# A change to a kernel

A Trainium2 kernel in raw Bass. Each change is traced through the code before it is run; then its result is given, and at the end why.

## The inputs

From the reference program:

~~~python
kernel_name = 'mk_gnn_ffn_d1_gnn_r8_b2bea6'
~~~

The reference program's inputs, by name, type and shape:

~~~text
x: float32 [1250, 512]
src: int32 [20000]
dst: int32 [20000]
edge_attr_64: float32 [20000, 64]
L0_gnn_W1: float32 [1088, 512]
L0_gnn_b1: float32 [512]
L0_gnn_W2: float32 [512, 512]
L0_gnn_b2: float32 [512]
L0_gnn_W3: float32 [1024, 512]
L0_gnn_b3: float32 [512]
L0_gnn_W4: float32 [512, 512]
L0_gnn_b4: float32 [512]
L0_gnn_gamma: float32 [512]
L0_gnn_beta: float32 [512]
L0_ffn_gate_weight: float32 [16, 512]
L0_ffn_w1: float32 [16, 256, 512]
L0_ffn_w2: float32 [16, 512, 256]
~~~

## The kernel

This version passes the check below. Parts that the changes do not touch are left out, as marked.

~~~python
from contextlib import ExitStack
import concourse.bass as bass
from concourse import mybir
F32 = mybir.dt.float32
F32R = mybir.dt.float32r
I32 = mybir.dt.int32
ALU = mybir.AluOpType
ACT = mybir.ActivationFunctionType
AX_X = mybir.AxisListType.X
NODES, HID, EDGES, EDIM = 1250, 512, 20000, 64
EXPERTS, FFN = 16, 256
P = 128
NB = 125
NE = NB + 1
BLOCKS = NODES // NB
KC = HID // P
# ... lines 17 to 26 left out
ROUTE_TILES = (TOP_K * NODES + EXPERTS * (P - 1)) // P
# ... lines 28 to 40 left out
def f32(ap):
    return ap.bitcast(F32)
def need(eng, sem, n):
    if not isinstance(n, int) or n > 0:
        eng.wait_ge(sem, n)
def item(i, c, slots=2, unroll=None):
    unroll = unroll or slots
    return i * unroll + c, c % slots, i * (unroll // slots) + c // slots
def within(n, count):
    return not isinstance(n, int) or 0 <= n < count
def steps(eng, step, first, last, lo, hi, unroll=2):
    for s in range(first, lo):
        step(0, s)
    with eng.Fori(0, (hi - lo + 1) // unroll) as i:
        for a in range(unroll):
            step(i, lo + a)
    for s in range(hi + 1, last + 1):
        step(0, s)
def gnn_ffn_kernel(nc, x, src, dst, edge_attr, W1, b1, W2, b2, W3, b3, W4, b4, gamma, beta, gate_w, w1, w2, out):
    top = ExitStack()
    with top:
# ... lines 62 to 69 left out
        def sb(name, shape, dt, ctx=top):
            return ctx.enter_context(nc.sbuf_tensor(name, shape, dt))
        ident = sb("ident", [P, P], F32)
        ones = sb("ones", [P, P], F32)
# ... lines 74 to 102 left out
def prologue(nc, T):
    x, src, dst, edge_attr = T["x"], T["src"], T["dst"], T["edge_attr"]
    W1, W2 = T["W1"], T["W2"]
    ident, ones, minus_r, plus_r, bias_r = T["ident"], T["ones"], T["minus_r"], T["plus_r"], T["bias_r"]
# ... lines 107 to 109 left out
    w1_raw, w1h, w1l = T["w_raw"], T["w1h"], T["w1l"]
# ... lines 111 to 113 left out
    with ctx:
        def sb(name, shape, dt):
            return ctx.enter_context(nc.sbuf_tensor(name, shape, dt))
        def pb(name, shape, dt=F32):
# ... lines 118 to 126 left out
        w2_raw = x_raw[:, 0:KC, :]
# ... lines 128 to 161 left out
        ps_t = pb("ps_t", [P, 2, 512])
        ps_a = pb("ps_a", [P, 2, 512])
        ps_b = pb("ps_b", [P, 2, 512])
        ps_m = pb("ps_m", [P, 512])
# ... lines 166 to 168 left out
        S = {n: sem(n) for n in names}
# ... lines 170 to 179 left out
        def _(sp):
# ... lines 181 to 183 left out
            for k in range(0, 2 * KC, KC):
                sp.dma_start(w1_raw[:, k:k + KC, :], W1[k * P:(k + KC) * P, :].rearrange("(k p) n -> p k n", p=P)).then_inc(w1_in[k // KC], 16)
# ... lines 186 to 193 left out
            sp.dma_start(w2_raw, W2.rearrange("(k p) n -> p k n", p=P)).then_inc(S["w2_in"], 16)
            def step(i, c):
                t, k, _ = item(i, c - 1)
                if within(t, BLOCKS):
                    sp.wait_ge(S["a_out"], t + 1)
                    sp.dma_start(src_rows[bass.ds(t, 1)].rearrange("a p d -> (a p) d"), tabs[:, k, 0, :]).then_inc(a_stored[k], 16)
                    sp.wait_ge(S["b_out"], t + 1)
                    sp.dma_start(dst_rows[bass.ds(t, 1)].rearrange("a p d -> (a p) d"), tabs[:, k, 1, :]).then_inc(b_stored[k], 16)
# ... lines 202 to 206 left out
        def _(pool):
# ... lines 208 to 227 left out
            for k in range(KC + KC // 2, 2 * KC):
                pool.wait_ge(S["w1_hi"], k + 1)
                nc.gpsimd.tensor_tensor(w1l[:, k, :], w1_raw[:, k, :], f32(w1h[:, k, :]), ALU.subtract).then_inc(S["w1_dst_lo"], 1)
# ... lines 231 to 233 left out
            def grouped():
# ... lines 235 to 243 left out
                with pool.If(unsorted > 0):
                    pool.wait_ge(S["pos_ready"], 1)
                    ea_cols = edge_attr.rearrange("(p j) d -> j p d", p=EP)
                    with pool.Fori(0, EJ) as j:
                        pool.dma_start(ea_row[:], ea_cols[bass.ds(j, 1)].rearrange("a p d -> (a p) d")).then_inc(S["scat_in"], 16)
                        nc.gpsimd.tensor_copy(rec_row[:], rec_i[:, bass.ds(j, 1), :].rearrange("p a r -> p (a r)")).then_inc(S["row_ready"], 1)
                        nc.gpsimd.tensor_copy(pos_row[:], pos_i[:, bass.ds(j, 1)]).then_inc(S["row_ready"], 1)
# ... lines 251 to 262 left out
            def step(i, c):
                t, k, _ = item(i, c)
                if within(t, BLOCKS) and not first_tiles(t):
                    pool.wait_ge(S["xn_ready"], t + 1)
                    need(pool, S["xt_tr"], t - 1)
                    nc.gpsimd.tensor_copy(xn_op[0:NB, k, :], xn_all[:, bass.ds(t, 1), :].rearrange("p a d -> p (a d)")).then_inc(S["op_ready"], 1)
# ... lines 269 to 283 left out
        def _(act):
            for n, b in enumerate(("b1", "b2", "b3", "b4")):
                act.dma_start(bias_raw[:, n, :], T[b].rearrange("(a n) -> a n", a=1).to_broadcast([2, HID])).then_inc(S["bias_in"], 16)
# ... lines 287 to 291 left out
            nc.scalar.activation(rs[:, 1, :], rs[:, 0, :], ACT.Exp, scale=-0.5).then_inc(S["rstd_ready"], 1)
            def w1_hi(half):
                act.wait_ge(w1_in[half], 16)
                for k in range(half * KC, (half + 1) * KC):
                    nc.scalar.activation(w1h[:, k, :], w1_raw[:, k, :], ACT.Copy).then_inc(S["w1_hi"], 1)
            w1_hi(0)
            def step(i, c):
                t, k, _ = item(i, c)
                if within(t, BLOCKS):
                    act.wait_ge(S["xt_tr"], t + 1)
                    need(act, S["b_ready"], t - 1)
                    nc.scalar.activation(xTh[:, k, :], ps_t[:, k, 0:KC * NE], ACT.Copy).then_inc(S["xT_hi"], 1)
                if isinstance(i, int) and c == 0:
                    act.wait_ge(S["bias_in"], 64)
                    nc.scalar.activation(bias_hi[:, 0, :], bias_raw[:, 0, :], ACT.Copy).then_inc(S["bias_hi_ready"], 1)
                    w1_hi(1)
                if isinstance(i, int) and c == 1:
                    nc.scalar.activation(bias_hi[:, 1:, :], bias_raw[:, 1:, :], ACT.Copy).then_inc(S["bias_hi_ready"], 1)
                t, k, used = item(i, c - 1)
                if within(t, BLOCKS):
                    act.wait_ge(S["a_ready"], t + 1)
                    need(act, a_stored[k], used * 16)
                    nc.scalar.activation(tabs[:, k, 0, :], ps_a[0:NB, k, :], ACT.Copy).then_inc(S["a_out"], 1)
                if isinstance(i, int) and c == 3:
                    act.wait_ge(S["w2_in"], 16)
                    nc.scalar.activation(W2h[:], w2_raw, ACT.Copy).then_inc(S["edge_hi"], 1)
                    act.wait_ge(S["wc_in"], 32)
                    nc.scalar.activation(Wch[:], wc_raw[:], ACT.Copy).then_inc(S["edge_hi"], 1)
            steps(act, step, 0, BLOCKS, 4, BLOCKS - 1)
        @block.vector
        def _(dve):
# ... lines 323 to 336 left out
            def normalised(first, end):
                for t in range(first, end):
                    nc.vector.tensor_scalar(xn_all[:, t, :], x_raw[0:NB, t, :], mv[:, t, 0:1], rs[:, 2, t:t + 1], ALU.subtract, ALU.mult).then_inc(S["xn_ready"], 1)
            normalised(0, 2)
            dve.wait_ge(S["const"], 1)
            for t in range(2):
                nc.vector.tensor_scalar(xn_op[0:NB, t, :], x_raw[0:NB, t, :], mv[:, t, 0:1], rs[:, 2, t:t + 1], ALU.subtract, ALU.mult).then_inc(S["op_ready"], 1)
            c.inc(nc.vector.tensor_copy(plus_r[:], ones[0:2, :]))
            c.inc(nc.vector.tensor_scalar(minus_r[:], ones[0:2, :], -1.0, None, ALU.mult))
            for k in range(KC):
                dve.wait_ge(S["w1_hi"], k + 1)
                nc.vector.tensor_tensor(w1l[:, k, :], w1_raw[:, k, :], f32(w1h[:, k, :]), ALU.subtract).then_inc(S["w1_lo"], 1)
            def bias_rows(first, end, ready):
# ... lines 350 to 353 left out
                nc.vector.scalar_tensor_tensor(out=bias_r[:, first:end, :], in0=hi, scalar=row_is1[0:2, 0:1], in1=raw,
                                               op0=ALU.mult, op1=ALU.add).then_inc(S["bias_ready"], 1)
# ... lines 356 to 395 left out
            def places():
                unsorted = dve.value_load(flag_i[0:1, 0:1], min_val=0, max_val=EDGES)
                with dve.If(unsorted > 0):
# ... lines 399 to 403 left out
                    nc.vector.tensor_tensor(rank[:, 0:BLOCKS, :], rank[:, 1:BLOCKS + 1, :], rank[:, 0:BLOCKS, :], ALU.subtract).then_inc(S["rank_step"], 1)
                    nc.vector.tensor_tensor(below[:, 0:BLOCKS, :], below[:, 1:BLOCKS + 1, :], below[:, 0:BLOCKS, :], ALU.subtract).then_inc(S["rank_step"], 1)
# ... lines 406 to 410 left out
                    nc.vector.tensor_tensor(rank[:, 0:BLOCKS, :], rank[:, 0:BLOCKS, :], below[:, 0:BLOCKS, :], ALU.mult).then_inc(S["rank_step"], 1)
# ... lines 412 to 415 left out
            def step(i, c):
                t, k, _ = item(i, c)
                if within(t, BLOCKS):
                    dve.wait_ge(S["xT_hi"], t + 1)
                    nc.vector.tensor_tensor(xTl[:, k, :], ps_t[:, k, 0:KC * NE], f32(xTh[:, k, :]), ALU.subtract).then_inc(S["xT_lo"], 1)
                if isinstance(i, int) and c == 0:
                    bias_rows(0, 1, 1)
                    for w in range(KC, KC + KC // 2):
                        dve.wait_ge(S["w1_hi"], w + 1)
                        nc.vector.tensor_tensor(w1l[:, w, :], w1_raw[:, w, :], f32(w1h[:, w, :]), ALU.subtract).then_inc(S["w1_dst_lo"], 1)
# ... lines 426 to 432 left out
                t, k, used = item(i, c - 1)
# ... lines 434 to 447 left out
        def _(pe):
            pe.wait_ge(S["const"], 1)
            def step(i, c):
# ... lines 451 to 476 left out
                if isinstance(i, int) and c == 2:
                    pe.wait_ge(S["cnt_ready"], 1)
                    nc.tensor.matmul(ps_m[:, 0:BLOCKS + 2], ones[0:EP, :], row_cnt[:], start=True, stop=True)
                    nc.tensor.matmul(ps_m[0:EP, 64:64 + BLOCKS + 2], tri[:], row_cnt[:], start=True, stop=True).then_inc(S["cnt_sum"], 1)
# ... lines 481 to 483 left out
def edge_phase(nc, T):
# ... lines 485 to 490 left out
    with ctx:
        def sb(name, shape, dt=F32):
# ... lines 493 to 519 left out
        S = {n: sem("e_" + n) for n in names}
# ... lines 521 to 531 left out
        def _(sp):
            def step(i, c):
                q, k, used = pair(i, c + 4)
                if within(q, PAIRS):
# ... lines 536 to 538 left out
                    for j in range(2):
                        first = sp.value_load(start_i[0:1, bass.ds(q * 2 + j, 1)], min_val=0, max_val=EDGES)
                        sp.dma_start(idx_sl[:, k, j, :], idx_scr[bass.ds(first, P), :]).then_inc(idx_in[k], 16)
                        sp.dma_start(ea_sl[:, k, j, :], ea_scr[bass.ds(first, P), :]).then_inc(ea_in[k], 16)
# ... lines 543 to 547 left out
        def _(pool):
# ... lines 549 to 554 left out
            def step(i, c):
                b, kb, b_used = pair(i, c + 2)
                g, kg, used = pair(i, c + 3)
                def source_rows():
                    pool.wait_ge(idx_in[kg], used * 32 + 32)
                    need(pool, S["pre_ready"], g - 1)
                    carry(g, 0, S["src_free"])
                    for j in range(2):
                        pool.indirect_dma_start(out=gath[:, kg, j, :], out_offset=None, in_=src_table[:, :],
                                                in_offset=bass.IndirectOffsetOnAxis(ap=idx_sl[:, kg, j, 0:1], axis=0)).then_inc(src_gath[kg], 16)
# ... lines 565 to 574 left out
                if within(b, PAIRS):
# ... lines 576 to 580 left out
                    nc.gpsimd.tensor_tensor(ea_hl[:, kb, :, EDIM:2 * EDIM], ea_sl[:, kb], f32(ea_hl[:, kb, :, 0:EDIM]), ALU.subtract).then_inc(S["split"], 1)
# ... lines 582 to 584 left out
                if within(q, PAIRS):
                    pool.wait_ge(S["msg_hi_ready"], q + 1)
                    need(pool, S["sum_ps"], q - 1)
                    nc.gpsimd.tensor_tensor(msg_lo[:, k], act2[:, k], f32(msg_hi[:, k]), ALU.subtract).then_inc(S["msg_lo_ready"], 1)
                for w in of_step(pool_parts, i, c):
                    pool.wait_ge(S["w3_hi"], hi_order.index(w) + 1)
                    nc.gpsimd.tensor_tensor(w3l[:, w, :], w_raw[:, w, :], f32(w3h[:, w, :]), ALU.subtract).then_inc(S["w3_lo"], 1)
            steps(pool, step, FIRST, LAST, LO, HI, UNROLL)
        @block.scalar
        def _(act):
            nc.scalar.preload_act_table_set(EXP_LN_SET)
            def step(i, c):
# ... lines 597 to 600 left out
                if second:
                    act.wait_ge(S["lin2_ps"], q2 + 1)
                    need(act, S["msg_lo_ready"], q2 - 1)
                    nc.scalar.activation(act2[:, k2], ps_2[:, k2], ACT.Exp, scale=-1.0).then_inc(S["exp2"], 1)
                r, kr, _ = pair(i, c - 1)
                if within(r, PAIRS):
                    act.wait_ge(S["hT_ps"], r + 1)
                    need(act, S["lin2_ps"], r - 1)
                    nc.scalar.activation(hTh[:, kr], ps_h[:], ACT.Copy).then_inc(S["hT_hi"], 1)
# ... lines 610 to 615 left out
                if first:
                    act.wait_ge(S["sq1"], q + 1)
                    nc.scalar.activation(act1[:, k], act1[:, k], ACT.Ln, bias=half_col[:], scale=0.5).then_inc(S["ln1"], 1)
                if second:
                    act.wait_ge(S["sq2"], q2 + 1)
                    nc.scalar.activation(act2[:, k2], act2[:, k2], ACT.Ln, bias=half_col[:], scale=0.5).then_inc(S["ln2"], 1)
                if first:
                    act.wait_ge(S["ln1"], q + 1)
                    nc.scalar.activation(act1[:, k], act1[:, k], ACT.Exp, scale=-1.0).then_inc(S["quot1"], 1)
# ... lines 625 to 629 left out
                if second:
                    act.wait_ge(S["ln2"], q2 + 1)
                    nc.scalar.activation(act2[:, k2], act2[:, k2], ACT.Exp, scale=-1.0).then_inc(S["quot2"], 1)
                for w in of_step(act_parts, i, c):
                    act.wait_ge(S["w3_in"], 16)
                    nc.scalar.activation(w3h[:, w, :], w_raw[:, w, :], ACT.Copy).then_inc(S["w3_hi"], 1)
            steps(act, step, FIRST, LAST, LO, HI, UNROLL)
        @block.vector
        def _(dve):
            def lo_parts(i, c):
                for w in of_step(dve_parts, i, c):
                    dve.wait_ge(S["w3_hi"], hi_order.index(w) + 1)
                    nc.vector.tensor_tensor(w3l[:, w, :], w_raw[:, w, :], f32(w3h[:, w, :]), ALU.subtract).then_inc(S["w3_lo"], 1)
            def step(i, c):
# ... lines 644 to 646 left out
                n, kn, used = pair(i, c + 1)
# ... lines 648 to 654 left out
                if within(g, PAIRS):
                    dve.wait_ge(S["quot2"], g + 1)
                    nc.vector.scalar_tensor_tensor(out=act2[:, kg], in0=act2[:, kg], scalar=1.0, in1=ps_2[:, kg],
                                                   op0=ALU.subtract, op1=ALU.mult).then_inc(S["msg_ready"], 1)
# ... lines 659 to 667 left out
                if within(n, PAIRS):
                    dve.wait_ge(S["lin1_ps"], n + 1)
                    dve.wait_ge(both_gath[kn], used * 32 + 32)
# ... lines 671 to 673 left out
                if within(a, PAIRS):
                    rows = []
                    for j in range(2):
                        b = dve.value_load(block_i[0:1, bass.ds(a * 2 + j, 1)], min_val=0, max_val=BLOCKS - 1)
                        rows.append(agg[:, bass.ds(b, 1), :].rearrange("p a d -> p (a d)"))
                r, kr, _ = pair(i, c - 1)
                if within(r, PAIRS):
                    dve.wait_ge(S["hT_hi"], r + 1)
                    nc.vector.tensor_tensor(hTl[:, kr], ps_h[:], f32(hTh[:, kr]), ALU.subtract).then_inc(S["hT_lo"], 1)
                for j in range(2):
# ... lines 684 to 687 left out
                    if within(g, PAIRS):
                        dve.wait_ge(S["dst_ready"], g + 1)
                        nc.vector.tensor_scalar(onehot[:, kg, j, :], iota_n[:], dloc[:, bass.ds(g * 2 + j, 1)], None, ALU.is_equal).then_inc(S["onehot_ready"], 1)
                if first:
                    dve.wait_ge(S["quot1"], q + 1)
                    nc.vector.scalar_tensor_tensor(out=act1[:, k], in0=act1[:, k], scalar=1.0, in1=pre[:, k],
                                                   op0=ALU.subtract, op1=ALU.mult).then_inc(S["h_ready"], 1)
                l, kl, lused = pair(i, c + 2)
                if within(l, PAIRS):
                    dve.wait_ge(idx_in[kl], lused * 32 + 32)
                    nc.vector.tensor_tensor(dloc[:, bass.ds(l * 2, 2)], idx_sl[:, kl, :, 2], block_off[:, bass.ds(l * 2, 2)], ALU.subtract).then_inc(S["dst_ready"], 1)
# ... lines 699 to 701 left out
            steps(dve, step, FIRST, LAST, LO, HI, UNROLL)
        @block.tensor
        def _(pe):
            def step(i, c):
# ... lines 706 to 708 left out
                def lin2(j, d, part, weights, last=False):
                    return nc.tensor.matmul(ps_2[:, kr, j, :], part[:, kr, j, d * P:(d + 1) * P], weights[:, d, :], start=False, stop=last)
                if within(n, PAIRS):
                    pe.wait_ge(S["split"], n + 1)
# ... lines 713 to 756 left out
            steps(pe, step, FIRST, LAST, LO, HI, UNROLL)
# ... lines 758 to 760 left out
def node_phase(nc, T):
# ... lines 762 to 765 left out
    E = EXPERTS
    KK = 2 * KC
    ctx = ExitStack()
    with ctx:
        def sb(name, shape, dt=F32):
            return ctx.enter_context(nc.sbuf_tensor(name, shape, dt))
        def pb(name, shape):
            return ctx.enter_context(nc.psum_tensor(name, shape, F32))
# ... lines 774 to 800 left out
        names = ("cat_zeroed u_zeroed first_op w4_in w4_hi w4_lo gb_in zeroed op_ready cat_ps cat_hi cat_lo lin_ps bounded exp sq ln quot "
                 "u_ready uT_ps uT_hi uT_lo out_ps y_ready xb_ready x1_ready y_stats y_scaled x1_stats post_y post_x var_y rstd_y var_x rstd_x xl_ready x1_done xlT_ps xlT_hi xlT_lo gate_in gateT_ps gate_hi gate_lo lg_ps lg_out").split()
        S = {n: sem(n) for n in names}
# ... lines 804 to 810 left out
        def _(sp):
            sp.dma_start(gate[:], T["gate_w"]).then_inc(S["gate_in"], 16)
            sp.dma_start(w_raw[:, 0:KC, :], T["W4"].rearrange("(k p) n -> p k n", p=P)).then_inc(S["w4_in"], 16)
            sp.dma_start(gamma_b[:], T["gamma"].rearrange("(a n) -> a n", a=1).to_broadcast([NB, HID])).then_inc(S["gb_in"], 16)
            sp.dma_start(beta_b[:], T["beta"].rearrange("(a n) -> a n", a=1).to_broadcast([NB, HID])).then_inc(S["gb_in"], 16)
            x_rows = T["x"].rearrange("(i p) d -> i p d", p=NB)
            xl_rows = xl_scr.rearrange("(i p) d -> i p d", p=NB)
            def step(i, c):
                z, kz, _ = item(i, c - 3)
                if within(z, BLOCKS):
                    sp.wait_ge(S["xl_ready"], z + 1)
                    sp.dma_start(xl_rows[bass.ds(z, 1)].rearrange("a p d -> (a p) d"), xl_op[0:NB, kz, :]).then_inc(xl_stored[kz], 16)
                t, k, _ = item(i, c + 1)
                if within(t, BLOCKS):
                    need(sp, S["x1_done"], t - 1)
                    sp.dma_start(x_sl[:, k, :], x_rows[bass.ds(t, 1)].rearrange("a p d -> (a p) d")).then_inc(x_in[k], 16)
            steps(sp, step, FIRST, LAST, LO, HI)
# ... lines 828 to 830 left out
        def _(pool):
# ... lines 832 to 834 left out
            def step(i, c):
                t, k, _ = item(i, c + 1)
                if within(t, BLOCKS) and not first_tile(t):
                    need(pool, S["cat_ps"], t - 1)
                    nc.gpsimd.tensor_copy(cat_op[0:NB, k, 0:HID], xn_all[:, bass.ds(t, 1), :].rearrange("p a d -> p (a d)"))
                    nc.gpsimd.tensor_copy(cat_op[0:NB, k, HID:2 * HID], agg[:, bass.ds(t, 1), :].rearrange("p a d -> p (a d)")).then_inc(S["op_ready"], 1)
                p, kp, used = item(i, c - 1)
                if within(p, BLOCKS):
                    pool.wait_ge(S["gb_in"], 32)
                    pool.wait_ge(x_in[kp], used * 16 + 16)
                    nc.gpsimd.tensor_tensor(x_sl[:, kp, :], x_sl[:, kp, :], beta_b[:], ALU.add).then_inc(S["xb_ready"], 1)
            steps(pool, step, FIRST, LAST, LO, HI)
        @block.scalar
        def _(act):
            nc.scalar.preload_act_table_set(EXP_LN_SET)
            act.wait_ge(S["cat_zeroed"], 1)
            nc.scalar.activation(cat_op[0:NB, 0, 0:HID], xn_all[:, 0, :], ACT.Copy).then_inc(S["first_op"], 1)
            act.wait_ge(S["gateT_ps"], 1)
            nc.scalar.activation(gateT[:, :, 0, :], ps_x[:, 0:KC * E].rearrange("p (q e) -> p q e", e=E), ACT.Copy).then_inc(S["gate_hi"], 1)
            def rstd(n, t, var, ready):
# ... lines 855 to 857 left out
                nc.scalar.activation(rs[:, n, 1:2], rs[:, n, 0:1], ACT.Exp, scale=-0.5).then_inc(S[ready], 1)
            def step(i, c):
                p, kp, _ = item(i, c - 2)
                if within(p, BLOCKS):
                    rstd(0, p, "var_y", "rstd_y")
                v, kv, _ = item(i, c - 1)
                if within(v, BLOCKS):
                    act.wait_ge(S["uT_ps"], v + 1)
                    need(act, S["out_ps"], v - 1)
                    nc.scalar.activation(uTh[:, kv, :], ps_v[:, 0:KC * NE], ACT.Copy).then_inc(S["uT_hi"], 1)
                t, k, _ = item(i, c)
                n, kn, _ = item(i, c + 1)
                if within(n, BLOCKS):
                    act.wait_ge(S["cat_ps"], n + 1)
                    need(act, S["lin_ps"], n - 1)
                    nc.scalar.activation(catTh[:, kn, :].rearrange("p (a n) -> p a n", a=2), ps_c[:, :, 0:KC * NE], ACT.Copy).then_inc(S["cat_hi"], 1)
                if first_tile(n):
                    act.wait_ge(S["w4_in"], 16)
                    for q in range(KC):
                        nc.scalar.activation(w4h[:, q, :], w_raw[:, q, :], ACT.Copy).then_inc(S["w4_hi"], 1)
# ... lines 878 to 883 left out
                z, _, _ = item(i, c - 4)
                if within(z, BLOCKS):
                    act.wait_ge(S["xlT_ps"], z + 1)
                    need(act, S["lg_ps"], z)
                    nc.scalar.activation(xlTh[:], ps_x[:, 0:KC * NE], ACT.Copy).then_inc(S["xlT_hi"], 1)
                if within(t, BLOCKS):
                    act.wait_ge(S["sq"], t + 1)
                    nc.scalar.activation(u[0:NB, k, :], u[0:NB, k, :], ACT.Ln, bias=half_col[0:NB, :], scale=0.5).then_inc(S["ln"], 1)
                    act.wait_ge(S["ln"], t + 1)
                    nc.scalar.activation(u[0:NB, k, :], u[0:NB, k, :], ACT.Exp, scale=-1.0).then_inc(S["quot"], 1)
                if within(p, BLOCKS):
                    act.wait_ge(S["x1_ready"], p + 1)
                    nc.scalar.activation(x1_all[:, bass.ds(p, 1), :].rearrange("p a d -> p (a d)"), y[:, kp, :], ACT.Copy).then_inc(S["x1_done"], 1)
                    rstd(1, p, "var_x", "rstd_x")
            steps(act, step, FIRST, LAST, LO, HI)
        @block.vector
        def _(dve):
# ... lines 901 to 904 left out
            nc.vector.tensor_tensor(gateT[:, :, 1, :], ps_x[:, 0:KC * E].rearrange("p (q e) -> p q e", e=E), f32(gateT[:, :, 0, :]), ALU.subtract).then_inc(S["gate_lo"], 1)
# ... lines 906 to 910 left out
            def step(i, c):
# ... lines 912 to 914 left out
                def newton(n, t, ready, name):
                    dve.wait_ge(S[ready], t * 2 + 2)
                    link(name, t * NEWTON + 1, nc.vector.tensor_tensor(rs[:, n, 2:3], rs[:, n, 1:2], rs[:, n, 1:2], ALU.mult))
                    link(name, t * NEWTON + 2, nc.vector.scalar_tensor_tensor(out=rs[:, n, 3:4], in0=mv[:, n, 1:2], scalar=EPS, in1=rs[:, n, 2:3],
                                                                              op0=ALU.add, op1=ALU.mult))
                    link(name, t * NEWTON + 3, nc.vector.tensor_scalar(rs[:, n, 4:5], rs[:, n, 3:4], -0.5, 1.5, ALU.mult, ALU.add))
                    link(name, t * NEWTON + 4, nc.vector.tensor_tensor(rs[:, n, 2:3], rs[:, n, 1:2], rs[:, n, 4:5], ALU.mult))
                def xl_lo():
                    w, _, _ = item(i, c - 4)
                    if within(w, BLOCKS):
                        dve.wait_ge(S["xlT_hi"], w + 1)
                        nc.vector.tensor_tensor(xlTl[:], ps_x[:, 0:KC * NE], f32(xlTh[:]), ALU.subtract).then_inc(S["xlT_lo"], 1)
                p, kp, _ = item(i, c - 2)
                yk = y[:, kp, :]
                if within(p, BLOCKS):
                    dve.wait_ge(S["out_ps"], p + 1)
                    nc.vector.tensor_tensor(yk, xn_all[:, bass.ds(p, 1), :].rearrange("p a d -> p (a d)"), ps_o[0:NB, kp, :], ALU.subtract).then_inc(S["y_ready"], 1)
# ... lines 932 to 936 left out
                z, kz, zused = item(i, c - 3)
                if within(z, BLOCKS):
# ... lines 939 to 941 left out
                    nc.vector.tensor_scalar(xl_op[0:NB, kz, :], y[:, kz, :], mv[:, 1, 0:1], rs[:, 1, 2:3], ALU.subtract, ALU.mult).then_inc(S["xl_ready"], 1)
                if within(p, BLOCKS):
                    dve.wait_ge(S["var_y"], p + 1)
                    nc.vector.scalar_tensor_tensor(out=yk, in0=yk, scalar=mv[:, 0, 0:1], in1=gamma_b[:], op0=ALU.subtract, op1=ALU.mult).then_inc(S["y_scaled"], 1)
                v, kv, _ = item(i, c - 1)
                if within(v, BLOCKS):
                    dve.wait_ge(S["uT_hi"], v + 1)
                    nc.vector.tensor_tensor(uTl[:, kv, :], ps_v[:, 0:KC * NE], f32(uTh[:, kv, :]), ALU.subtract).then_inc(S["uT_lo"], 1)
                l, _, _ = item(i, c - 5)
                if within(l, BLOCKS):
                    dve.wait_ge(S["lg_ps"], l + 1)
                    nc.vector.tensor_copy(lg[:, bass.ds(l, 1), :].rearrange("p a e -> p (a e)"), ps_x[0:NB, 0:2 * E]).then_inc(S["lg_out"], 1)
                n, kn, _ = item(i, c + 1)
                if within(n, BLOCKS):
                    dve.wait_ge(S["cat_hi"], n + 1)
                    nc.vector.tensor_tensor(catTl[:, kn, :].rearrange("p (a n) -> p a n", a=2), ps_c[:, :, 0:KC * NE],
                                            f32(catTh[:, kn, :]).rearrange("p (a n) -> p a n", a=2), ALU.subtract).then_inc(S["cat_lo"], 1)
                t, k, _ = item(i, c)
                if first_tile(n):
                    for q in range(KC):
                        dve.wait_ge(S["w4_hi"], q + 1)
                        nc.vector.tensor_tensor(w4l[:, q, :], w_raw[:, q, :], f32(w4h[:, q, :]), ALU.subtract).then_inc(S["w4_lo"], 1)
# ... lines 964 to 969 left out
                if within(p, BLOCKS):
# ... lines 971 to 973 left out
                    nc.vector.scalar_tensor_tensor(out=yk, in0=yk, scalar=rs[:, 0, 2:3], in1=x_sl[:, kp, :], op0=ALU.mult, op1=ALU.add).then_inc(S["x1_ready"], 1)
# ... lines 975 to 982 left out
                if within(t, BLOCKS):
                    dve.wait_ge(S["quot"], t + 1)
                    nc.vector.scalar_tensor_tensor(out=u[0:NB, k, :], in0=u[0:NB, k, :], scalar=1.0, in1=ps_u[0:NB, k, :],
                                                   op0=ALU.subtract, op1=ALU.mult).then_inc(S["u_ready"], 1)
            steps(dve, step, FIRST, LAST, LO, HI)
        @block.tensor
        def _(pe):
# ... lines 990 to 994 left out
            def step(i, c):
                t, k, _ = item(i, c)
# ... lines 997 to 1009 left out
                v, kv, _ = item(i, c - 1)
# ... lines 1011 to 1016 left out
                n, kn, _ = item(i, c + 1)
# ... lines 1018 to 1026 left out
                l, _, _ = item(i, c - 5)
# ... lines 1028 to 1036 left out
                z, kz, _ = item(i, c - 4)
# ... lines 1038 to 1055 left out
            steps(pe, step, FIRST, LAST, LO, HI)
def ffn_phase(nc, T):
    ident, ones, tri, lg = T["ident"], T["ones"], T["tri"], T["lg"]
    x1_all, xl_scr, route_scr, out = T["x1_all"], T["xl_scr"], T["route_scr"], T["out"]
    E, FC, RT = EXPERTS, FFN // P, ROUTE_TILES
    WS = 4
    GB = 512 // NB
    ctx = ExitStack()
    with ctx:
        def sb(name, shape, dt=F32):
            return ctx.enter_context(nc.sbuf_tensor(name, shape, dt))
        def pb(name, shape):
            return ctx.enter_context(nc.psum_tensor(name, shape, F32))
        def sem(name):
            return ctx.enter_context(nc.semaphore("f_" + name))
        w1Th = sb("w1Th", [P, E, KC, FFN], F32R)
        w1Tl = sb("w1Tl", [P, E, KC, FFN], F32R)
# ... lines 1073 to 1094 left out
        empty = sb("empty", [RT, P], I32)
        iota_r = sb("iota_r", [P, RT])
        reach = sb("reach", [P, RT, E])
        expert_f = sb("expert_f", [P, RT])
        expert_i = sb("expert_i", [P, RT], I32)
        route_i = sb("route_i", [RT, P], I32)
        route_f = sb("route_f", [RT, P])
        valid = sb("valid", [P, RT])
        row_i = sb("row_i", [P, RT], I32)
        gwT = sb("gwT", [E, NODES])
        w_raw = sb("f_w_raw", [P, WS, FC * HID])
        w1_raw = w_raw[:].rearrange("p s (c d) -> p s c d", c=FC)
        w2_raw = w_raw[:].rearrange("p s (q f) -> p s q f", q=KC)
        carrier = sb("f_carrier", [1, 2])
        row_sl = sb("row_sl", [P, 2, 1], I32)
        xg = sb("xg", [P, 2, HID])
        xgTh = sb("xgTh", [P, 2, HID], F32R)
        xgTl = sb("xgTl", [P, 2, HID], F32R)
        hs = sb("hs", [P, 2, FFN])
        hsum = sb("hsum", [P, FC, E])
        hm = sb("hm", [P, FC, E])
        spread_hm = sb("spread_hm", [P, 2, FC, P])
# ... lines 1117 to 1123 stand in the diff
        ps_b = pb("f_ps_b", [P, 512])
# ... lines 1125 to 1131 stand in the diff
        block = ctx.enter_context(nc.Block())
        FIRST, LAST, LO, HI, UNROLL = -3, RT + 2, 4, RT - 4, 4
        def tile(i, c):
            return item(i, c, unroll=UNROLL)
        def bank(k, f):
            return (ps_t, ps_s)[k % 2][:, f, :]
        def flat(ap):
            return ap.rearrange("p a b -> p (a b)")
        @block.sync
        def _(sp):
            w1_rows = T["w1"].rearrange("e (c p) d -> e p c d", p=P)
            w2_rows = T["w2"].rearrange("e (q p) f -> e p q f", p=P)
            def load_w1(i, c):
                e, k, _ = item(i, c, WS)
                need(sp, S["w1T_ps"], (e - (WS - 1)) * FC)
                sp.dma_start(w1_raw[:, k], w1_rows[bass.ds(e, 1)].rearrange("a p c d -> (a p) c d")).then_inc(w1_in[k], 16)
            steps(sp, load_w1, 0, E - 1, WS, E - 1, WS)
            def load_w2(i, c):
# ... lines 1150 to 1156 stand in the diff
                sp.wait_ge(S["res_done"], t + 1)
                sp.dma_start(out[t * NB:(t + 1) * NB, :], x1_all[:, t, :]).then_inc(S["res_out"], 16)
            sp.wait_ge(S["res_out"], 16 * BLOCKS)
        @block.gpsimd
        def _(pool):
            nc.gpsimd.iota(order[:], [[-1, E]], base=E, channel_multiplier=0, allow_small_or_imprecise_dtypes=True).then_inc(S["const"], 1)
            nc.gpsimd.iota(token1[:], [[NB, BLOCKS]], base=1, channel_multiplier=1).then_inc(S["const"], 1)
            nc.gpsimd.iota(iota_r[:], [[1, RT]], base=0, channel_multiplier=0, allow_small_or_imprecise_dtypes=True).then_inc(S["const"], 1)
            nc.gpsimd.memset(empty[:], 0).then_inc(S["const"], 1)
            nc.gpsimd.memset(hsum[:], 0.0).then_inc(S["const"], 1)
            pool.wait_ge(S["const"], 5)
            pool.dma_start(route_scr.rearrange("(t p) a -> t (p a)", p=P), empty[:]).then_inc(S["empty_out"], 16)
            pool.wait_ge(S["empty_out"], 16)
            pool.wait_ge(S["pos_ready"], 1)
            for s in range(TOP_K):
                for b in range(BLOCKS):
                    pool.indirect_dma_start(out=route_scr[:, :], out_offset=bass.IndirectOffsetOnAxis(ap=pos_i[:, s, b:b + 1], axis=0),
                                            in_=token1[:, b:b + 1], in_offset=None).then_inc(S["scattered"], 16)
            pool.wait_ge(S["scattered"], 16 * TOP_K * BLOCKS)
            pool.dma_start(route_i[:], route_scr.rearrange("(t p) a -> t (p a)", p=P)).then_inc(S["route_in"], 16)
            def step(i, c):
                g, k, _ = tile(i, c + 2)
                if within(g, RT):
                    pool.wait_ge(S["row_ready"], g + 1)
                    need(pool, S["xgT_ps"], g - 1)
                    pool.wait_ge(S["carried"], g + 1)
                    nc.gpsimd.tensor_tensor(carrier[:, 0:1], carrier[:, 1:2], carrier[:, 1:2], ALU.add).then_inc(S["carried"], 1)
                    pool.indirect_dma_start(out=xg[:, k, :], out_offset=None, in_=xl_scr[:, :],
# ... lines 1185 to 1190 stand in the diff
                e, e_slot, _ = item(i, c, WS)
                for f in range(FC):
                    act.wait_ge(S["w1T_ps"], e * FC + (f + 1))
                    nc.scalar.activation(w1Th[:, bass.ds(e, 1), :, f * P:(f + 1) * P].rearrange("p a q f -> p (a q) f"),
                                         bank(e_slot, f).rearrange("p (q f) -> p q f", q=KC), ACT.Copy).then_inc(S["w1T_hi"], 1)
            def softmax_exp():
                act.wait_ge(S["diff"], 1)
                nc.scalar.activation(wt[:, 1, :], wt[:, 0, :], ACT.Exp).then_inc(S["exp_out"], 1)
            steps(act, hi_w1, 0, E - 1, 4, E - 1, 4)
            softmax_exp()
            act.wait_ge(S["gw_ps"], 1)
            for n, ps in enumerate((ps_n[0:E, 0, :], ps_n[0:E, 1, :], ps_b[0:E, :])):
                cols = slice(n * GB * NB, min((n + 1) * GB, BLOCKS) * NB)
                nc.scalar.activation(gwT[:, cols], ps[:, 0:cols.stop - cols.start], ACT.Copy).then_inc(S["gw_out"], 1)
            def step(i, c):
                n, kn, _ = tile(i, c + 1)
                if within(n, RT):
                    act.wait_ge(S["xgT_ps"], n + 1)
                    need(act, S["h_ps"], n - 1)
                    nc.scalar.activation(xgTh[:, kn, :], ps_t[:, kn, :], ACT.Copy).then_inc(S["xgT_hi"], 1)
                t, k, _ = tile(i, c)
                if within(t, RT):
                    act.wait_ge(S["h_ps"], t + 1)
                    need(act, S["sum_ps"], t - 1)
                    nc.scalar.activation(hs[:, k, :], ps_n[:, k, 0:FFN], ACT.Silu).then_inc(S["h_act"], 1)
            steps(act, step, FIRST, LAST, LO, HI, UNROLL)
            def diagonal(i, c):
                e, k, _ = item(i, c, WS)
                need(act, S["mean_ps"], e - 1)
                for f in range(FC):
                    ins = nc.scalar.activation(spread_hm[:, k % 2, f, :], ident[:], ACT.Copy, scale=hm[:, f, bass.ds(e, 1)])
# ... lines 1222 to 1229 stand in the diff
            def spread(ap):
                return ap.unsqueeze(2).to_broadcast([NB, BLOCKS, E])
            orders = order[:].unsqueeze(1).to_broadcast([NB, BLOCKS, E])
            dve.wait_ge(S["const"], 5)
            def largest(src, n, hot):
                c.step(nc.vector.tensor_reduce(out=best[:, n, :], in_=src, axis=AX_X, op=ALU.max))
                c.step(nc.vector.tensor_tensor(rank_a[:], src, spread(best[:, n, :]), ALU.is_equal))
                c.step(nc.vector.tensor_tensor(rank_a[:], rank_a[:], orders, ALU.mult))
                c.step(nc.vector.tensor_reduce(out=best[:, 2 + n, :], in_=rank_a[:], axis=AX_X, op=ALU.max))
                c.step(nc.vector.tensor_tensor(hot, orders, spread(best[:, 2 + n, :]), ALU.is_equal))
            c.step(nc.vector.tensor_tensor(logit[:], lg[:, :, 0:E], lg[:, :, E:2 * E], ALU.add))
            largest(logit[:], 0, hot1[:])
            c.step(nc.vector.scalar_tensor_tensor(out=flat(rank_b[:]), in0=flat(hot1[:]), scalar=-1e30, in1=flat(logit[:]), op0=ALU.mult, op1=ALU.add))
            largest(rank_b[:], 1, hot2[:])
            nc.vector.tensor_tensor(wt[:, 0, :], best[:, 1, :], best[:, 0, :], ALU.subtract).then_inc(S["diff"], 1)
# ... lines 1245 to 1247 left out
            c.inc(nc.vector.tensor_tensor_scan(out=flat(seen[:]), data0=ones[0:NB, 0:1].to_broadcast([NB, E * BLOCKS]), data1=flat(mask[:]), initial=0.0,
                                               op0=ALU.mult, op1=ALU.add))
            c.inc(nc.vector.tensor_tensor_scan(out=mscan[:], data0=ones[0:NB, 0:E], data1=msum[:], initial=0.0, op0=ALU.mult, op1=ALU.add))
            dve.wait_ge(S["cnt_ps"], 1)
            c.step(nc.vector.tensor_copy(cnt[:], ps_m[:, 0:E]))
# ... lines 1253 to 1255 left out
            c.step(nc.vector.tensor_tensor_scan(out=tend[:], data0=ones[:, 0:E], data1=ntile[:], initial=0.0, op0=ALU.mult, op1=ALU.add))
            c.step(nc.vector.tensor_tensor(base[:], tend[0:NB, :], ntile[0:NB, :], ALU.subtract))
            c.step(nc.vector.scalar_tensor_tensor(out=base[:], in0=base[:], scalar=float(P), in1=ps_m[0:NB, 64:64 + E], op0=ALU.mult, op1=ALU.add))
            c.step(nc.vector.tensor_tensor(base[:], base[:], mscan[:], ALU.subtract))
            c.step(nc.vector.scalar_tensor_tensor(out=base[:], in0=msum[:], scalar=-1.0, in1=base[:], op0=ALU.add, op1=ALU.add))
            c.step(nc.vector.tensor_tensor(seen[:], seen[:], base[:].unsqueeze(2).to_broadcast([NB, E, BLOCKS]), ALU.add))
            for s, (hot, rank) in enumerate(((hot1, rank_a), (hot2, rank_b))):
                c.step(nc.vector.tensor_tensor(rank[:], hot[:], seen[:].rearrange("p e b -> p b e"), ALU.mult))
                c.step(nc.vector.tensor_reduce(out=pos_f[:, s, :], in_=rank[:], axis=AX_X, op=ALU.add))
            nc.vector.tensor_copy(flat(pos_i[:]), flat(pos_f[:])).then_inc(S["pos_ready"], 1)
            c.step(nc.vector.tensor_tensor(reach[:], iota_r[:].unsqueeze(2).to_broadcast([P, RT, E]), tend[:].unsqueeze(1).to_broadcast([P, RT, E]), ALU.is_ge))
# ... lines 1267 to 1270 left out
            def lo_w1(i, c):
                e, e_slot, _ = item(i, c, WS)
                for f in range(FC):
                    dve.wait_ge(S["w1T_hi"], e * FC + (f + 1))
                    part = (slice(None), bass.ds(e, 1), slice(None), slice(f * P, (f + 1) * P))
                    nc.vector.tensor_tensor(w1Tl[part].rearrange("p a q f -> p (a q) f"), bank(e_slot, f).rearrange("p (q f) -> p q f", q=KC),
                                            f32(w1Th[part]).rearrange("p a q f -> p (a q) f"), ALU.subtract).then_inc(S["w1T_lo"], 1)
            steps(dve, lo_w1, 0, E - 1, 4, E - 1, 4)
# ... lines 1279 to 1281 left out
            c.step(nc.vector.tensor_tensor(wt[:, 2, :], wt[:, 3, :], wt[:, 1, :], ALU.mult))
            c.inc(nc.vector.tensor_tensor(hot1[:], hot1[:], spread(wt[:, 3, :]), ALU.mult))
            c.step(nc.vector.tensor_tensor(hot2[:], hot2[:], spread(wt[:, 2, :]), ALU.mult))
# ... lines 1285 to 1288 left out
            c.inc(nc.vector.tensor_scalar(valid[:], ps_m[:, 0:RT], 0.0, None, ALU.is_gt))
            nc.vector.tensor_scalar(row_i[:], ps_m[:, 0:RT], -1.0, 0.0, ALU.add, ALU.max).then_inc(S["rows_ready"], 1)
            dve.wait_ge(S["rows_ready"], 1)
            c.wait()
            def step(i, c):
                g, k, used = tile(i, c + 3)
                if within(g, RT):
                    need(dve, gathered[k], used * 16)
                    nc.vector.tensor_copy(row_sl[:, k, :], row_i[:, bass.ds(g, 1)]).then_inc(S["row_ready"], 1)
                m, km, _ = tile(i, c - 3)
                if within(m, RT):
                    e = dve.value_load(expert_i[0:1, bass.ds(m, 1)], min_val=0, max_val=E - 1)
                    cols = hsum[:, :, bass.ds(e, 1)].rearrange("p f a -> p (f a)")
                    dve.wait_ge(S["sum_ps"], m + 1)
                    need(dve, S["summed"], m)
                    nc.vector.tensor_tensor(cols, cols, ps_s[:, km, 0:FC], ALU.add).then_inc(S["summed"], 1)
                n, kn, _ = tile(i, c + 1)
                if within(n, RT):
                    dve.wait_ge(S["xgT_hi"], n + 1)
                    nc.vector.tensor_tensor(xgTl[:, kn, :], ps_t[:, kn, :], f32(xgTh[:, kn, :]), ALU.subtract).then_inc(S["xgT_lo"], 1)
            steps(dve, step, FIRST, LAST, LO, HI, UNROLL)
            dve.wait_ge(S["summed"], RT)
# ... lines 1311 to 1325 stand in the diff
                nc.vector.tensor_tensor(x1_all[:, t, :], x1_all[:, t, :], ps, ALU.add).then_inc(S["res_done"], 1)
        @block.tensor
        def _(pe):
            pe.wait_ge(S["mask_ready"], 1)
            nc.tensor.matmul(ps_m[:, 0:E], ones[0:NB, :], msum[:], start=True, stop=True)
            nc.tensor.matmul(ps_m[0:NB, 64:64 + E], tri[:], msum[:], start=True, stop=True).then_inc(S["cnt_ps"], 1)
            def transposes(i, c):
                e, k, used = item(i, c, WS)
                pe.wait_ge(w1_in[k], used * 16 + 16)
                for f in range(FC):
                    need(pe, S["w1T_lo"], (e - 2) * FC + (f + 1))
                    for q in range(KC):
                        ins = nc.tensor.transpose(bank(k, f)[:, q * P:(q + 1) * P], w1_raw[:, k, f, q * P:(q + 1) * P], ident[:])
                    ins.then_inc(S["w1T_ps"], 1)
            steps(pe, transposes, 0, E - 1, WS, E - 1, WS)
            pe.wait_ge(S["gw_ready"], 1)
            for b in range(BLOCKS):
                ps = (ps_n[0:E, 0, :], ps_n[0:E, 1, :], ps_b[0:E, :])[b // GB]
                ins = nc.tensor.transpose(ps[:, b % GB * NB:(b % GB + 1) * NB], gw[:, b, :], ident[0:NB, 0:NB])
            ins.then_inc(S["gw_ps"], 1)
            pe.wait_ge(S["route_ready"], 1)
            nc.tensor.transpose(ps_m[:, 0:RT], route_f[:], ident[0:RT, 0:RT]).then_inc(S["route_ps"], 1)
# ... lines 1348 to 1351 left out
            def step(i, c):
                t, k, _ = tile(i, c)
                if within(t, RT):
                    e = pe.value_load(expert_i[0:1, bass.ds(t, 1)], min_val=0, max_val=E - 1)
                n, kn, used = tile(i, c + 1)
                if within(n, RT):
                    pe.wait_ge(gathered[kn], used * 16 + 16)
                    need(pe, S["xgT_lo"], n - 1)
                    for q in range(KC):
                        ins = nc.tensor.transpose(ps_t[:, kn, q * P:(q + 1) * P], xg[:, kn, q * P:(q + 1) * P], ident[:])
                    ins.then_inc(S["xgT_ps"], 1)
                m, km, _ = tile(i, c - 2)
                if within(m, RT):
                    pe.wait_ge(S["h_act"], m + 1)
                    need(pe, S["summed"], m - 1)
                    for f in range(FC):
                        ins = nc.tensor.matmul(ps_s[:, km, f:f + 1], hs[:, km, f * P:(f + 1) * P], valid[:, bass.ds(m, 1)], start=True, stop=True)
                    ins.then_inc(S["sum_ps"], 1)
                if within(t, RT):
                    wh = w1Th[:, bass.ds(e, 1), :, :].rearrange("p a q f -> p (a q) f")
                    wl = w1Tl[:, bass.ds(e, 1), :, :].rearrange("p a q f -> p (a q) f")
                    pe.wait_ge(S["xgT_lo"], t + 1)
                    need(pe, S["h_act"], t - 1)
                    for q in range(KC):
                        hi, lo = xgTh[:, k, q * P:(q + 1) * P], xgTl[:, k, q * P:(q + 1) * P]
                        nc.tensor.matmul(ps_n[:, k, 0:FFN], hi, wh[:, q, :], start=(q == 0), stop=False)
                        nc.tensor.matmul(ps_n[:, k, 0:FFN], hi, wl[:, q, :], start=False, stop=False)
                        ins = nc.tensor.matmul(ps_n[:, k, 0:FFN], lo, wh[:, q, :], start=False, stop=(q == KC - 1))
                    ins.then_inc(S["h_ps"], 1)
            steps(pe, step, FIRST, LAST, LO, HI, UNROLL)
            def means(i, c):
# ... lines 1383 to 1389 stand in the diff
            steps(pe, means, 0, E - 1, WS, E - 1, WS)
            pe.wait_ge(S["y_done"], E)
# ... lines 1392 to 1402 stand in the diff
def kernel(**inputs):
    import numpy as _np
    import concourse.bacc as _bacc
    from concourse import mybir as _mybir
    from concourse.bass_utils import run_bass_kernel_spmd as _run
    nc = _bacc.Bacc("TRN2", target_bir_lowering=False, num_devices=1)
    arrays, args = {}, []
    for name in _INS:
        a = _np.ascontiguousarray(inputs[name])
        arrays[f"in_{name}_dram"] = a
        args.append(nc.dram_tensor(f"in_{name}_dram", a.shape, _mybir.dt.from_np(a.dtype), kind="ExternalInput").ap())
    for i, (shape, dtype) in enumerate(_OUTS):
        dt = _mybir.dt.from_np(_np.dtype(dtype))
        args.append(nc.dram_tensor(f"out_{i}_dram", shape, dt, kind="ExternalOutput").ap())
    gnn_ffn_kernel(nc, *args)
    r = _run(nc, [arrays], core_ids=[0])
    return r.results[0]["out_0_dram"]
~~~

## The check

Each version is built for the chip and then run in the instruction-level simulator with its race detector on. The run must end, and the outputs must be finite and agree with the reference within bounds. A version can fail by a data race, a semaphore race, a deadlock, NaN or inf, wrong values, a read of memory that it has not written, or a refusal by the build. The simulator fills memory that was never written with NaN and refuses most reads of bytes that still belong to an earlier tile.

## Change 1, to the kernel above

~~~diff
--- before.py
+++ after.py
@@ -1117,7 +1117,9 @@
         junk_y = xg[:].rearrange("p s d -> p (s d)").rearrange("p (q f) -> p q f", q=KC)
         y_col = sb("y_col", [P, 2, KC])
         yT = sb("yT", [P, KC, E])
-        y = w1_raw[0:E, 0, 0, :]
+        ROWS = 2 * 32 + E
+        gw3 = w1Th[0:ROWS].rearrange("p e q f -> p (e q f)")[:, 0:NODES + NE - NB]
+        y3 = xgTh[0:ROWS, 0, :]
         ps_t = pb("f_ps_t", [P, 2, 512])
         ps_n = pb("f_ps_n", [P, 2, 512])
         ps_s = pb("f_ps_s", [P, 2, 512])
@@ -1125,7 +1127,7 @@
         ps_m = pb("f_ps_m", [P, 512])
         names = ("const empty_out step hot_ready diff exp_out gw_ready mask_ready cnt_ps pos_ready scattered route_in route_ready route_ps rows_ready tiles_ready "
                  "gw_ps gw_out w1T_ps w1T_hi w1T_lo zeroed row_ready xgT_ps xgT_hi xgT_lo h_ps h_act sum_ps summed hm_ready carried "
-                 "spread mean_ps y_step y_done yT_ps y_out res_ps res_done res_out").split()
+                 "spread mean_ps y_step y_done yT_ps out_zeroed gw3_hi gw3_lo y3_hi y3_lo res_ps res_done res_out").split()
         S = {n: sem(n) for n in names}
         w1_in, w2_in = ([sem(f"{n}{k}") for k in range(WS)] for n in ("w1_in", "w2_in"))
         gathered = [sem(f"gathered{k}") for k in range(2)]
@@ -1150,7 +1152,7 @@
                 e, k, _ = item(i, c, WS)
                 if isinstance(e, int) and e < WS:
                     sp.wait_ge(S["w1T_ps"], E * FC)
-                need(sp, S["y_done"], e - (WS - 1))
+                need(sp, S["y_step"], (e - (WS - 1)) * KC)
                 sp.dma_start(w2_raw[:, k], w2_rows[bass.ds(e, 1)].rearrange("a p q f -> (a p) q f")).then_inc(w2_in[k], 16)
             steps(sp, load_w2, 0, E - 1, WS, E - 1, WS)
             for t in range(BLOCKS):
@@ -1185,6 +1187,11 @@
                                             in_offset=bass.IndirectOffsetOnAxis(ap=row_sl[:, k, 0:1], axis=0)).then_inc(gathered[k], 16)
             nc.gpsimd.memset(carrier[:], 0.0).then_inc(S["carried"], 1)
             steps(pool, step, FIRST, LAST, LO, HI, UNROLL)
+            pool.wait_ge(S["h_ps"], RT)
+            for part in (gw3, y3):
+                nc.gpsimd.tensor_scalar(part, ones[0:ROWS, 0:1].to_broadcast(list(part.shape)), 0.0, None, ALU.mult).then_inc(S["out_zeroed"], 1)
+            pool.wait_ge(S["gw3_hi"], 2)
+            nc.gpsimd.tensor_tensor(gw3[64:64 + E, 0:NODES], gwT[:], f32(gw3[0:E, 0:NODES]), ALU.subtract).then_inc(S["gw3_lo"], 1)
         @block.scalar
         def _(act):
             def hi_w1(i, c):
@@ -1222,8 +1229,12 @@
                 ins.then_inc(S["spread"], 1)
             act.wait_ge(S["hm_ready"], 1)
             steps(act, diagonal, 0, E - 1, WS, E - 1, WS)
+            act.wait_ge(S["out_zeroed"], 2)
+            for r in (0, 32):
+                nc.scalar.activation(gw3[r:r + E, 0:NODES], gwT[:], ACT.Copy).then_inc(S["gw3_hi"], 1)
             act.wait_ge(S["yT_ps"], 1)
-            nc.scalar.activation(y, ps_m[0:E, :], ACT.Copy).then_inc(S["y_out"], 1)
+            for r in (0, 64):
+                nc.scalar.activation(y3[r:r + E, :], ps_m[0:E, :], ACT.Copy).then_inc(S["y3_hi"], 1)
         @block.vector
         def _(dve):
             c = Count(dve, S["step"])
@@ -1311,15 +1322,21 @@
             nc.vector.tensor_tensor(hm[:], hsum[:], inv[:].unsqueeze(1).to_broadcast([P, FC, E]), ALU.mult).then_inc(S["hm_ready"], 1)
             def output(i, c):
                 e, k, used = item(i, c, WS)
-                dve.wait_ge(w2_in[k], used * 16 + 16)
-                dve.wait_ge(S["mean_ps"], e + 1)
-                need(dve, S["y_step"], e * KC)
-                for q in range(KC):
-                    nc.vector.tensor_tensor_reduce(out=junk_y[:, q, :], in0=w2_raw[:, k, q, :], in1=ps_n[:, k % 2, 0:FFN], scale=1.0, scalar=0.0,
-                                                   op0=ALU.mult, op1=ALU.add, accum_out=y_col[:, k % 2, q:q + 1]).then_inc(S["y_step"], 1)
-                dve.wait_ge(S["y_step"], e * KC + KC)
-                nc.vector.tensor_copy(yT[:, :, bass.ds(e, 1)].rearrange("p q a -> p (q a)"), y_col[:, k % 2, :]).then_inc(S["y_done"], 1)
-            steps(dve, output, 0, E - 1, WS, E - 1, WS)
+                if within(e, E):
+                    dve.wait_ge(w2_in[k], used * 16 + 16)
+                    dve.wait_ge(S["mean_ps"], e + 1)
+                    need(dve, S["y_step"], e * KC)
+                    need(dve, S["y_done"], e - 1)
+                    for q in range(KC):
+                        nc.vector.tensor_tensor_reduce(out=junk_y[:, q, :], in0=w2_raw[:, k, q, :], in1=ps_n[:, k % 2, 0:FFN], scale=1.0, scalar=0.0,
+                                                       op0=ALU.mult, op1=ALU.add, accum_out=y_col[:, k % 2, q:q + 1]).then_inc(S["y_step"], 1)
+                d, kd, _ = item(i, c - 1, WS)
+                if within(d, E):
+                    dve.wait_ge(S["y_step"], d * KC + KC)
+                    nc.vector.tensor_copy(yT[:, :, bass.ds(d, 1)].rearrange("p q a -> p (q a)"), y_col[:, kd % 2, :]).then_inc(S["y_done"], 1)
+            steps(dve, output, 0, E, WS, E - 1, WS)
+            dve.wait_ge(S["y3_hi"], 1)
+            nc.vector.tensor_tensor(y3[32:32 + E, :], ps_m[0:E, :], f32(y3[0:E, :]), ALU.subtract).then_inc(S["y3_lo"], 1)
             for t in range(BLOCKS):
                 dve.wait_ge(S["res_ps"], t + 1)
                 ps = (ps_t[0:NB, t % 2, :], ps_s[0:NB, t % 2, :])[t // 2 % 2]
@@ -1383,7 +1400,7 @@
                 e, k, _ = item(i, c, WS)
                 k = k % 2
                 pe.wait_ge(S["spread"], e + 1)
-                need(pe, S["y_done"], e - 1)
+                need(pe, S["y_step"], (e - 1) * KC)
                 for f in range(FC):
                     ins = nc.tensor.matmul(ps_n[:, k, f * P:(f + 1) * P], ones[:], spread_hm[:, k, f, :], start=True, stop=True)
                 ins.then_inc(S["mean_ps"], 1)
@@ -1392,11 +1409,13 @@
             for q in range(KC):
                 ins = nc.tensor.transpose(ps_m[0:E, q * P:(q + 1) * P], yT[:, q, :], ident[:])
             ins.then_inc(S["yT_ps"], 1)
-            pe.wait_ge(S["y_out"], 1)
+            pe.wait_ge(S["gw3_lo"], 1)
+            pe.wait_ge(S["y3_hi"], 2)
+            pe.wait_ge(S["y3_lo"], 1)
             for t in range(BLOCKS):
                 need(pe, S["res_done"], t - 3)
-                ps = (ps_t[0:NB, t % 2, :], ps_s[0:NB, t % 2, :])[t // 2 % 2]
-                nc.tensor.matmul(ps, gwT[:, t * NB:(t + 1) * NB], y, start=True, stop=True).then_inc(S["res_ps"], 1)
+                ps = (ps_t[0:NE, t % 2, :], ps_s[0:NE, t % 2, :])[t // 2 % 2]
+                nc.tensor.matmul(ps, gw3[:, t * NB:t * NB + NE], y3, start=True, stop=True).then_inc(S["res_ps"], 1)
 _INS = ["x", "src", "dst", "edge_attr_64", "L0_gnn_W1", "L0_gnn_b1", "L0_gnn_W2", "L0_gnn_b2", "L0_gnn_W3", "L0_gnn_b3",
         "L0_gnn_W4", "L0_gnn_b4", "L0_gnn_gamma", "L0_gnn_beta", "L0_ffn_gate_weight", "L0_ffn_w1", "L0_ffn_w2"]
 _OUTS = [((NODES, HID), "float32")]
~~~

### Trace

1. The hunks in order.
- H1: `y` goes. `ROWS = 80`; `gw3` is a view of `w1Th[0:80]`, 1251 columns; `y3` is `xgTh[0:80, 0, :]`, 512 columns. Both are F32R.
- H2: semaphore `y_out` is replaced by `out_zeroed gw3_hi gw3_lo y3_hi y3_lo`.
- H3: `load_w2` reuses a `w_raw` slot on `y_step` instead of `y_done`.
- H4: Pool waits `h_ps >= RT`, zeroes `gw3` and `y3`, then writes `gw3[64:80]` after `gw3_hi >= 2`.
- H5: ACT writes `gw3` rows 0 and 32 from `gwT`, and `y3` rows 0 and 64 from `ps_m`.
- H6: the `yT` copy lags one expert, with a new `y_done` wait; DVE then writes `y3[32:48]` from `ps_m` and `y3[0:16]`.
- H7: `means` reuses `ps_n[:, k]` on `y_step`.
- H8: PE waits on three new semaphores; the final matmul has K = 80 and M = NE = 126.

2. H3. Can expert e overwrite slot e % 4 while expert e−4 is read? `y_step` gains KC = 4 per expert. e=4: wait (4−3)·4 = 4, all four reduces of expert 0. e=9: 24, experts 0..5 done, slot last used by 5. e=15: 48, experts 0..11. The reduces are the only readers of `w2_raw` printed, so the reuse is ordered. The removed `y` in `w_raw` no longer shares the slot.

3. H7. `ps_n[:, e % 2]` was last read by the reduces of expert e−2. e=2: `y_step >= 4`, expert 0 done. e=15: 56, experts 0..13 done. Expert e−1 reads the other bank, since each `[P, 2, 512]` half is 2 KiB. Closed by `need(pe, S["y_step"], (e - 1) * KC)`.

4. H6 loop. `steps(dve, output, 0, E, WS, E - 1, WS)`: static c = 0..3, a loop of (15−4+1)//4 = 3 trips giving e = 4..15, then static c = 16.
- c=0: e=0 reduces; d = −1 fails `within`.
- c=1: e=1, `need y_done 0` skipped; d=0 waits `y_step >= 4`, copies `y_col[:, 0]`.
- c=2: e=2 writes `y_col[:, 0]` after `y_done >= 1`, the copy of expert 0 issued at c=1.
- Loop, a=0: `item(i, 3, 4)` gives d = 4i+3, kd = 3, column 1; d is odd, so it agrees with the slot expert d wrote.
- c=16: e=16 skipped; d=15 waits `y_step >= 64`, `y_done` reaches 16.
PE's `wait_ge(S["y_done"], E)` is met. `junk_y` rewrites stay behind `need(dve, S["y_step"], e * KC)`. Any cycle? DVE expert e needs `mean_ps >= e+1`, which needs the reduces of e−2, and `w2_in`, which needs those of e−4; all are earlier. None forms.

5. H4 zeroing. Are `w1Th` and `xgTh` still in use? PE reads both only in the `h_ps` matmul group; `h_ps >= RT` comes from the last matmul, and matmuls complete in program order. DVE reads `xgTh` for `xgTl`, and PE waited `xgT_lo >= t+1` before each group, so those reads precede `h_ps = RT`. DVE's `lo_w1` reads of `w1Th` precede its `xgT_lo` increments on the strict FIFO Vector queue; lines 1348 to 1351 are left out. The value is `ones · 0.0 = 0`, read from `ones`, so no stale bytes enter. All 80 × 1251 and 80 × 512 elements are written, including column 1250 and the gap rows 16–31, 48–63.

6. H5 `gw3`. `act.wait_ge(S["out_zeroed"], 2)` needs both Pool increments, the full count. `gwT` was written earlier by ACT, long before the intervening tile loop with its waits through `h_act`, `sum_ps`, `hm_ready`. Output starts 0 and 32 are quadrant starts. Pool's subtract waits `gw3_hi >= 2`, which follows `out_zeroed >= 2`, so its write of rows 64–79 is also behind its own zeroing; this meets the warning in the Trainium skill, "GPSIMD Engine Reference", that consecutive Pool instructions are no barrier between cores. Both inputs start at partition 0, the output at 64. The Trainium skill does not say whether a Pool elementwise instruction may write partitions other than those it reads; it describes each core as serving its own 16. This is an open legality point that the printed lines do not settle.

7. H5 and H6 on `ps_m`. ACT, after `yT_ps >= 1`, issues two copies:
- r=0: reads `ps_m[0:16, :]`, writes `y3[0:16]`, `y3_hi` → 1.
- r=64: reads `ps_m[0:16, :]` again, writes `y3[64:80]`, `y3_hi` → 2.
DVE: `dve.wait_ge(S["y3_hi"], 1)`, then `tensor_tensor(y3[32:32 + E, :], ps_m[0:E, :], f32(y3[0:E, :]), ...)`.
SBUF side: DVE reads rows 0–15, complete at count 1 since the ACT queue is strict FIFO, and writes rows 32–47; ACT writes rows 64–79. These are disjoint, and the zeroing is ordered through ACT's `out_zeroed` wait.
PSUM side: is DVE's read of `ps_m` ordered with ACT's second read? At count 1 the r=64 copy is next in ACT's queue with no wait before it. DVE starts on the same increment. `ps_m` is `[P, 512]` fp32, one bank, and both read partitions 0–15, quadrant 0, all 512 columns. No line makes DVE wait for count 2 or ACT wait for `y3_lo`. The Trainium skill, "PSUM — Partial Sum Buffer", states that two engines on one bank × quadrant collide, a ScalarE read with a VectorE read included, and that colliding readers mostly get wrong data. The other hi/lo splits, such as `xgTh`/`xgTl`, have ACT's single read of the bank finished before DVE's wait releases; here a second ACT read remains outstanding. The two reads are unordered on every schedule: a PSUM bank conflict.

8. H8 arithmetic. Rows 0–15: gw hi · y hi; rows 32–47: gw hi · y lo; rows 64–79: gw lo · y hi; the gaps are zero on both sides. The sum is gw·y less the lo·lo term. t=0 reads columns 0..125, t=9 reads 1125..1250, within 1251. Output row 125 is extra; DVE reads only `[0:NB]`. N = 512 fills one bank.

9. H8 waits. `gw3_lo >= 1` implies `gw3_hi >= 2` and the zeroing; `y3_hi >= 2` and `y3_lo >= 1` are full counts. Bank reuse: t=4 reuses `ps_t[:, 0]` after `res_done >= 1`; t=9 uses `ps_t[:, 1]`, last used by t=5, after `res_done >= 6`. `y3_hi >= 1` is met by one queue's first increment only, so no semaphore ambiguity arises. No space is added; all new names are views.

10. Weighing. The slot reuse, the loop counts and the arithmetic close. The Pool partition shift of step 6 is an open point, and the passing code shows no printed case to decide it. The fault the printed lines do show is step 7: ACT's r=64 copy and DVE's subtract read bank `ps_m`, quadrant 0, with only `y3_hi >= 1` between the engines. The forecast is a failure by that PSUM bank conflict.

Verdict before the run: it fails with a data race (chance of passing: 22 in 100).

### Result

The version failed with a data race.

~~~text
PsumBankConflict: PSUM bank conflict (core 0): DVE READ(f_ps_m) and the earlier Activation READ(f_ps_m) both use PSUM bank 7, partitions 0-31, and nothing orders them: the earlier instruction is Activation instruction #1061 and engine DVE is only synchronized with Activation instructions through #1060.
Prior Instruction I-6624 : ACT Activation out=[dt.float32r@xgTh_set+65536:[[1024, 16], [1, 512]]] in=[dt.float32@f_ps_m_set:[[512, 16], [1, 512]], 0, 1, 0] func=ActivationFunctionType.Copy  update:S[f_y3_hi]++1
Current Instruction I-7278 : DVE TensorTensor wait:S[f_y3_hi]>=1 out=[dt.float32r@xgTh_set+32768:[[1024, 16], [1, 512]]] in=[dt.float32@f_ps_m_set:[[512, 16], [1, 512]], dt.float32@xgTh_set:[[1024, 16], [1, 512]]] op=AluOpType.subtract  update:S[f_y3_lo]++1
~~~

## Trying a fix

Step 7 found this fault. The message's Activation #1061 is the second `y3_hi` copy of bank 7, `f_ps_m`; DVE's wait for 1 covers only #1060. The subtract must follow both ACT reads. Raising DVE's count to 2 does this without touching the copies.

~~~diff
--- before.py
+++ after.py
@@ -1336,5 +1336,5 @@
                     nc.vector.tensor_copy(yT[:, :, bass.ds(d, 1)].rearrange("p q a -> p (q a)"), y_col[:, kd % 2, :]).then_inc(S["y_done"], 1)
             steps(dve, output, 0, E, WS, E - 1, WS)
-            dve.wait_ge(S["y3_hi"], 1)
+            dve.wait_ge(S["y3_hi"], 2)
             nc.vector.tensor_tensor(y3[32:32 + E, :], ps_m[0:E, :], f32(y3[0:E, :]), ALU.subtract).then_inc(S["y3_lo"], 1)
             for t in range(BLOCKS):
~~~

ACT makes exactly two `y3_hi` increments and needs nothing from DVE between them, so count 2 orders both PSUM reads before the subtract and forms no cycle. PE already waits for 2, and no space is added. What remains is a second fault in the final matmul with 80 rows and 126 output partitions, or in its accuracy bounds; the shapes and zeroed gaps close on paper, so a pass is likely. Chance of passing: 88 in 100.

The patched version passed the check.

The run confirms that count 2 ends the conflict and that no second fault stood behind it in the simulator; the patched version was not run on a chip. The patch cures the fault. It gives up any overlap between DVE's subtract and ACT's row-64 copy, which the shared bank forbade. The loop could instead be split so that the row-64 copy waits for `y3_lo`; no run tested that. So "must follow both ACT reads" is too strong: DVE's read and the row-64 copy need an order, and either may come first.

## Why change 1 failed

The rule comes from the Trainium skill, "PSUM — Partial Sum Buffer": two engines on one bank × quadrant collide, reads against reads included. Before the change, the single copy into `y` was the only printed reader of `ps_m` after `yT_ps`.

A chip would be harmed too: where the reads overlap, that page reports `PSUM_COLLISION`, status 1004, and mostly wrong data for colliding readers (not run on a chip).

The trace in hindsight. Step 7 decided it and holds. Step 6's open doubt, Pool writing `gw3[64:64 + E, 0:NODES]` from inputs at partition 0, is settled for the build and the simulator: the patched version keeps that line and passes. The trace named no second fault, and the patched version keeps the slot reuse and counts of steps 2 to 4 unchanged. Step 5 noted left-out PE lines and rested the order of the `lo_w1` reads on Vector queue order instead.

To carry over. When two engines access the same PSUM bank × quadrant and one of them does so more than once, check that each of its accesses is ordered against the other engine's, before or after it. A wait that covers only the first access leaves the later ones unordered unless they are ordered after the other engine's access in turn, directly or through a third engine. Disjoint outputs and read-only access do not make the pair safe.
